# A change to a kernel

A Trainium2 kernel in raw Bass. Each change is traced through the code before it is run; then its result is given, and at the end why.

## The inputs

From the reference program:

~~~python
kernel_name = 'mk_adaln_ffn_d1_seqx_r2_1dd338'
~~~

The reference program's inputs, by name, type and shape:

~~~text
x: float32 [4, 1024, 512]
cond_512: float32 [4, 256]
L0_cond_W: float32 [1536, 512]
L0_cond_b: float32 [512]
L0_ffn_w1: float32 [2048, 512]
L0_ffn_b1: float32 [2048]
L0_ffn_w2: float32 [512, 2048]
L0_ffn_b2: float32 [512]
~~~

## The kernel

This version passes the check below. Parts that the changes do not touch are left out, as marked.

~~~python
from contextlib import ExitStack
import concourse.bass as bass
from concourse import mybir
ALU = mybir.AluOpType
ACT = mybir.ActivationFunctionType
AX = mybir.AxisListType
F32 = mybir.dt.float32
F32R = mybir.dt.float32r
BF16 = mybir.dt.bfloat16
I32 = mybir.dt.int32
I16 = mybir.dt.int16
I8 = mybir.dt.int8
U8 = mybir.dt.uint8
P = 128
TB = 512
EPS = 1e-8
LOWEST = -3.0e38
INT_EDGE = 2.0 ** 31
BANKS = 8
CONDB_AT, B1_AT = 64, 128
def adaln_quantized_ffn(nc, x, cond, cond_w, cond_b, w1, b1, w2, b2, out):
    B, S, D = x.shape
    C = cond.shape[1]
    F = w1.shape[0]
    T = B * S
    NB = T // TB
    KD = D // P
    FT = F // P
    TJ = TB // P
    KC = 2 * KD
    CK = C // P
    Q = P // 4
    SLOTS = NB // 2
    FQ = FT // 4
    WC = 4 * D
    HB = FT * TB
    assert S == 2 * TB and D == TB and F == WC and NB == 2 * B == 2 * KD and NB % 4 == 0
    x_blocks = x.rearrange("b s d -> (b s) d").rearrange("(n p j) d -> n p (j d)", p=P, j=TJ)
    out_blocks = out.rearrange("b s d -> (b s) d").rearrange("(n p j) d -> n p (j d)", p=P, j=TJ)
    cw_rows = cond_w.rearrange("(k p) o -> p k o", p=P)
    w1_chunks = w1.rearrange("(c j p) d -> c p j d", p=P, j=4)
    w2_chunks = w2.rearrange("(c p) f -> c p f", p=P)
    spill = nc.dram_tensor("hidden_spill", [SLOTS, P, HB], F32, kind="Internal").ap()
    with ExitStack() as ctx:
        def sb(name, shape, dt=F32, stack=ctx):
            return stack.enter_context(nc.sbuf_tensor(name, shape, dt))
        def sem(name):
            return ctx.enter_context(nc.semaphore(name))
        ident = sb("ident", [P, P])
        ident_bf = sb("ident_bf", [P, P], BF16)
        ones_row = sb("ones_row", [1, P])
        fold = sb("fold", [P, B])
        condb_col = sb("condb_col", [P, KD])
        b1_col = sb("b1_col", [P, FT])
        xsum = sb("xsum", [P, NB * KD])
        raw_max = sb("raw_max", [P, NB * KD])
        bias1 = sb("bias1", [P, KD, B])
        bias1_inv = sb("bias1_inv", [P, KD, B])
        top1 = sb("top1", [P, B, KD])
        col = sb("col", [P, 1])
        peak = sb("peak", [1, 1])
        s_in = sb("s_in", [P, 1])
        s_in_inv = sb("s_in_inv", [P, 1])
        wmax = sb("wmax", [P, 2, 4])
        winv = sb("winv", [P, 2, 4])
        sw1 = sb("sw1", [P, FT])
        sw2 = sb("sw2", [P, KD])
        s1 = sb("s1", [P, FT])
        s1_inv = sb("s1_inv", [P, FT])
        qb1 = sb("qb1", [P, FT])
        qb1_t = sb("qb1_t", [P, FT])
        qb1_i = sb("qb1_i", [P, FT], I32)
        hmax = sb("hmax", [P, FT])
        htop = sb("htop", [P, FT])
        s_h = sb("s_h", [P, 1])
        s_h_inv = sb("s_h_inv", [P, 1])
        s_quant = sb("s_quant", [P, FT])
        s2_b = sb("s2_b", [P, D])
        b2_b = sb("b2_b", [P, D])
        steps = sb("steps", [P, 2, 4, TB], I16)
        w1_t = sb("w1_t", [P, FT, KD, P], BF16)
        w2_t = sb("w2_t", [P, FT, D], BF16)
# ... lines 83 to 90 left out
        hidden = sb("hidden", [P, SLOTS * HB])
        raw = hidden[:, 2 * HB:4 * HB]
# ... lines 93 to 100 left out
        bias_in = rows[:, 0:(KD + CK) * Q].rearrange("p (k q) -> p k q", q=Q)
        act_q = pool_r[:, :].bitcast(BF16)
        x_res = pool_r
        w_in = pool_q[:, :].rearrange("p (b c) -> p b c", b=2)
        hid_q = [w1_t[:, :, :, :].rearrange("p f k q -> p f (k q)"),
                 pool_q[:, :].bitcast(BF16).rearrange("p (f t) -> p f t", t=TB)]
        bias_parts = steps[:, 0, 0:2, :].bitcast(F32).rearrange("p a b -> p (a b)")
        b2_tmp = steps[:, 1, 0:2, :].bitcast(F32).rearrange("p a b -> p (a b)")
        steps_u8 = steps[:, :, :, :].bitcast(U8).rearrange("p a b t -> p (a b t)")
        bank = [ctx.enter_context(nc.psum_tensor(f"bank{i}", [P, 512], F32)) for i in range(BANKS)]
        XT = bank[0:4]
        REL = bank[4:6]
        x0_landed = sem("x0_landed")
        x_landed = [sem("x_landed0"), sem("x_landed1")]
# ... lines 115 to 120 left out
        ident_ready = sem("ident_ready")
        dve_step = sem("dve_step")
        cols_turned = sem("cols_turned")
        cw_hi_ready = sem("cw_hi_ready")
# ... lines 125 to 127 left out
        lo_ready = sem("lo_ready")
        rel_done = sem("rel_done")
        rel_taken = sem("rel_taken")
        winv_ready = sem("winv_ready")
        sw_ready = sem("sw_ready")
        w_steps_ready = sem("w_steps_ready")
        w_bf_ready = sem("w_bf_ready")
        w_turned = sem("w_turned")
        cols_taken = sem("cols_taken")
        mean_ready = sem("mean_ready")
        bias_done = sem("bias_done")
        parts_ready = sem("parts_ready")
        top_ready = sem("top_ready")
        top_turned = sem("top_turned")
        peak_ready = sem("peak_ready")
        peak_spread = sem("peak_spread")
        s_in_ready = sem("s_in_ready")
        act_steps_ready = sem("act_steps_ready")
        first_act_ready = sem("first_act_ready")
        act_q_ready = sem("act_q_ready")
        sw2_spread = sem("sw2_spread")
        sw2_copied = sem("sw2_copied")
        h_done = sem("h_done")
        h_taken = sem("h_taken")
        spilled = [sem("spilled0"), sem("spilled1")]
        reloaded = [sem("reloaded0"), sem("reloaded1")]
        xres_landed = [sem("xres_landed0"), sem("xres_landed1")]
        s_quant_ready = sem("s_quant_ready")
        steps_ready = sem("steps_ready")
        first_hid_ready = sem("first_hid_ready")
        hid_ready = sem("hid_ready")
        y_done = sem("y_done")
# ... lines 160 to 166 left out
        def _(sp):
            def load_x(n, par):
                sp.dma_start(x_in[:, par, :, :].rearrange("p j d -> p (j d)"),
                             x_blocks[bass.ds(n, 1), :, :].rearrange("a p c -> (a p) c")
                             ).then_inc(x_landed[par], 16)
            def load_w(chunks, n, par):
                dst = w_in[:, par, :]
                src = chunks[bass.ds(n, 1)]
                if chunks is w1_chunks:
                    dst = dst.rearrange("p (j d) -> p j d", j=4)
                    src = src.rearrange("a p j d -> (a p) j d")
                else:
                    src = src.rearrange("a p f -> (a p) f")
                sp.dma_start(dst, src).then_inc(w_landed[par], 16)
            def load_half(h, landed):
                half = slice(h * TJ // 2, (h + 1) * TJ // 2)
                sp.dma_start(x_in[:, 0, half, :].rearrange("p j d -> p (j d)"),
                             x_blocks[0, :, half.start * D:half.stop * D]).then_inc(landed, 16)
            def load_cw(chunks):
                for k in chunks:
                    sp.dma_start(cw_in[:, k, :], cw_rows[:, k, :]).then_inc(cw_landed[k], 16)
# ... lines 188 to 200 left out
            def turn_w(n):
                sp.wait_ge(w_bf_ready, 1 + n + 1)
                if n < KD:
                    dst = w1_t[:, 4 * n:4 * n + 4, :, :].rearrange("p f k q -> p (f k) q")
                else:
                    dst = w2_t[:, :, (n - KD) * P:(n - KD + 1) * P]
                sp.dma_start_transpose(dst, w_bf).then_inc(w_turned, 16)
# ... lines 208 to 223 left out
            with sp.Fori(0, SLOTS // 2) as it:
                for par in range(2):
                    n = 2 * it + par
                    sp.wait_ge(spilled[par], 16 + 16 * FQ * it)
                    for q in range(FQ):
                        sp.wait_ge(h_taken, BANKS + FT * n + 4 * (q + 1))
                        sp.dma_start(
                            spill[bass.ds(n, 1), :, q * 4 * TB:(q + 1) * 4 * TB].rearrange("a p c -> (a p) c"),
                            hidden[:, bass.ds(n * HB + q * 4 * TB, 4 * TB)]).then_inc(spilled[par], 16)
            for i in range(SLOTS):
                sp.wait_ge(h_done, FT * (2 * i + 2))
# ... lines 235 to 238 left out
            def reload(n, it, par):
                sp.wait_ge(reloaded[par], 16 + 16 * FQ * it)
                for q in range(FQ):
                    sp.wait_ge(hid_ready, 2 + FQ * n + q + 1)
                    sp.dma_start(
                        hidden[:, bass.ds(n * HB + q * 4 * TB, 4 * TB)],
                        spill[bass.ds(n, 1), :, q * 4 * TB:(q + 1) * 4 * TB].rearrange("a p c -> (a p) c")
                    ).then_inc(reloaded[par], 16)
            def store(n, slot, blk, par):
                sp.wait_ge(y_taken, 2 + n + 1)
                sp.dma_start(out_blocks[bass.ds(blk, 1), :, :].rearrange("a p c -> (a p) c"),
                             x_res[:, bass.ds(slot * WC, WC)]).then_inc(stored[par], 16)
# ... lines 251 to 272 left out
        def _(pool):
            pool.memset(ident[:, :], 0.0).then_inc(zeroed, 1)
            pool.memset(ident_bf[:, :], 0.0).then_inc(zeroed, 1)
            pool.wait_ge(zeroed, 2)
            for m in (ident, ident_bf):
                pool.affine_select(out=m[:, :], in_=m[:, :], compare_op=ALU.not_equal, fill=1.0, base=0,
                                   pattern=[[-1, P]], channel_multiplier=1).then_inc(ident_ready, 1)
        @block.tensor
        def _(pe):
            pe.wait_ge(ident_ready, 2)
            def keep_warm(products, moving, free_bank):
                for _ in range(products):
                    pe.matmul(free_bank[:, 0:moving.shape[-1]], ident_bf[:, :], moving, start=True, stop=True)
            def turn_x(n, it, par):
                pe.wait_ge(x_landed[par], 16 * (it + 1))
                for k in range(KD):
                    pe.wait_ge(lo_ready, KD * (n - 1) + k + 1)
                    for j in range(TJ):
                        mm = pe.transpose(XT[k][:, j * P:(j + 1) * P], x_in[:, par, j, k * P:(k + 1) * P],
                                          ident[:, :])
                    mm.then_inc(x_turned, 1)
            def relation(n, par, ot):
                pe.wait_ge(rel_taken, KD * n + ot + 1)
                for k in range(KD):
                    if ot == 0:
                        pe.wait_ge(lo_ready, KD * n + k + 1)
                        pe.wait_ge(cw_lo_ready, k + 1)
                    for m, (w, v) in enumerate(((cw_hi, x_hi), (cw_hi, x_lo), (cw_lo, x_hi))):
                        mm = pe.matmul(REL[ot % 2][:, :], w[:, k, ot * P:(ot + 1) * P], v[:, par, k, :],
                                       start=(k == 0 and m == 0), stop=(k == KD - 1 and m == 2))
                mm.then_inc(rel_done, 1)
            for h, landed in enumerate((x0_landed, x_landed[0])):
                keep_warm((20, 9)[h], ident_bf[:, :], REL[0])
                pe.wait_ge(landed, 16)
                for k in range(KD):
# ... lines 308 to 310 left out
                    if h == 1:
                        mm.then_inc(x_turned, 1)
            pe.wait_ge(rows_landed, 48)
            turned = bank[7]
            for k in range(CK):
                pe.transpose(turned[:, k * B:(k + 1) * B], cond_rows[:, k, :], ident[0:B, 0:B])
            pe.transpose(turned[:, CONDB_AT:CONDB_AT + KD], condb_rows, ident[0:KD, 0:KD])
            pe.transpose(turned[:, B1_AT:B1_AT + FT], b1_rows, ident[0:FT, 0:FT]).then_inc(cols_turned, 1)
            with pe.Fori(0, NB // 2 - 1) as it:
                for par in range(2):
# ... lines 321 to 333 left out
            for k in range(KC):
                v = bias_in[:, k if k < KD else KD + (k - KD) % CK, :]
                mm = pe.matmul(XT[0][(k % 4) * Q:(k % 4 + 1) * Q, :], v, cw_rest[:, k, :],
                               start=(k < 4), stop=(k >= KC - 4))
            mm.then_inc(bias_done, 1)
            n = NB - 1
            for ot in range(2):
# ... lines 341 to 343 left out
            for k in range(KD):
                mm = pe.matmul(XT[3][:, k * B:(k + 1) * B], bias_parts[:, k * P:(k + 1) * P], fold[:, :],
                               start=True, stop=True)
            mm.then_inc(bias_done, 1)
            for ot in range(2, KD):
                relation(n, 1, ot)
            def spread_peak(count, moving, free_bank):
                pe.wait_ge(top_ready, count)
                pe.transpose(XT[0][0:1, 0:P], col[:, :], ident[:, :]).then_inc(top_turned, 1)
                keep_warm(2, moving, free_bank)
                pe.wait_ge(peak_ready, count)
                pe.matmul(XT[1][:, 0:1], ones_row[:, :], peak[:, :], start=True, stop=True
                          ).then_inc(peak_spread, 1)
            warm_w1 = w1_t[:, 0, :, :].rearrange("p k q -> p (k q)")
            pe.wait_ge(cols_taken, 1)
            pe.wait_ge(w_turned, 16 * KD)
            keep_warm(5, warm_w1, bank[6])
            spread_peak(1, warm_w1, bank[6])
            pe.wait_ge(sw_ready, NB)
            for k in range(KD):
                mm = pe.matmul(XT[2][:, k * P:(k + 1) * P], sw2[:, k:k + 1].to_broadcast([P, P]),
                               ident[:, :], start=True, stop=True)
            mm.then_inc(sw2_spread, 1)
            keep_warm(4, warm_w1, bank[6])
            pe.wait_ge(sw2_copied, 1)
            def product1(n, ft):
                pe.wait_ge(h_taken, FT * n + ft + 1)
                for k in range(KD):
                    mm = pe.matmul(bank[ft % BANKS][:, :], w1_t[:, ft, k, :],
                                   act_q[:, bass.ds(n * (KD * TB) + k * TB, TB)],
                                   start=(k == 0), stop=(k == KD - 1))
                mm.then_inc(h_done, 1)
            pe.wait_ge(h_taken, BANKS)
            for k in range(KD):
                pe.wait_ge(first_act_ready, k + 1)
                for ft in range(BANKS):
                    mm = pe.matmul(bank[ft][:, :], w1_t[:, ft, k, :], act_q[:, k * TB:(k + 1) * TB],
                                   start=(k == 0), stop=(k == KD - 1))
                    if k == KD - 1:
                        mm.then_inc(h_done, 1)
            for ft in range(BANKS, FT):
                product1(0, ft)
            for blocks in ((1, SLOTS), (SLOTS, NB)):
                with pe.Fori(*blocks) as n:
                    pe.wait_ge(act_q_ready, 1 + n + 1)
                    for ft in range(FT):
                        product1(n, ft)
            pe.wait_ge(h_taken, FT * (NB - 1) + BANKS + 11)
            pe.wait_ge(w_turned, 16 * NB)
            keep_warm(6, w2_t[:, 0, :], bank[2])
            spread_peak(2, w2_t[:, 0, :], bank[2])
            keep_warm(8, w2_t[:, 0, :], bank[2])
            pe.sem_inc(y_done, 1)
            def product2(n, par, tiles, first=False):
                for ft in range(FT):
                    if first and ft < 4:
                        pe.wait_ge(first_hid_ready, ft + 1)
                    elif ft % 4 == 0:
                        pe.wait_ge(hid_ready, 2 + FQ * n + ft // 4 + 1)
                    for j in tiles:
                        mm = pe.matmul(bank[TJ * par + j][:, :], hid_q[par][:, ft, j * P:(j + 1) * P],
                                       w2_t[:, ft, :], start=(ft == 0), stop=(ft == FT - 1))
                mm.then_inc(y_done, 1)
            for n in range(2):
                pe.wait_ge(y_taken, n + 1)
                product2(n, n, range(TJ), first=(n == 0))
            with pe.Fori(1, NB // 2 - 1) as it:
                for par in range(2):
# ... lines 412 to 415 left out
            pe.wait_ge(y_taken, NB - 1 + 1)
            for i, (j, y_bank, cols) in enumerate(last_pieces):
                if i == TJ:
                    pe.wait_ge(y_taken, NB + 1)
                for ft in range(FT):
                    if i == 0 and ft % 4 == 0:
                        pe.wait_ge(hid_ready, 2 + FQ * (NB - 1) + ft // 4 + 1)
                    mm = pe.matmul(y_bank[:, cols], hid_q[1][:, ft, j * P:(j + 1) * P], w2_t[:, ft, cols],
                                   start=(ft == 0), stop=(ft == FT - 1))
                mm.then_inc(y_done, 1)
        @block.scalar
        def _(act):
            def take_hi(n, par, chunks=range(KD)):
                for k in chunks:
                    act.wait_ge(x_turned, KD * n + k + 1)
                    act.activation(x_hi[:, par, k, :], XT[k][:, :], ACT.Copy,
                                   accum_out=xsum[:, bass.ds(n * KD + k, 1)]).then_inc(hi_ready, 1)
            def quantize_w(n, par, w2_rows):
                act.wait_ge(winv_ready, n + 1)
                act.wait_ge(w_bf_ready, 1 + n)
                for j in range(4):
                    s = 0 if w2_rows else j
                    act.activation(w_steps[:, j * D:(j + 1) * D], w_in[:, par, j * D:(j + 1) * D], ACT.Copy,
                                   scale=winv[:, par, s:s + 1]).then_inc(w_steps_ready, 1)
            act.sem_inc(act_q_ready, 2)
            act.sem_inc(act_steps_ready, SLOTS + 1)
            def take_cw(k):
                act.wait_ge(cw_landed[k], 16)
                act.activation(cw_hi[:, k, :], cw_in[:, k, :], ACT.Copy).then_inc(cw_hi_ready, 1)
            for k in range(KD // 2):
                take_cw(k)
            take_hi(0, 0, range(KD // 2))
            for k in range(KD // 2, KD):
                take_cw(k)
                take_hi(0, 0, [k])
            with act.Fori(0, KD // 2) as it:
                for par in range(2):
                    n = 2 * it + par
                    take_hi(n + 1, 1 - par)
                    quantize_w(n, par, False)
            for n in range(KD, NB):
                if n + 1 < NB:
                    take_hi(n + 1, (n + 1) % 2)
                quantize_w(n, n % 2, True)
            act.wait_ge(sw2_spread, 1)
            act.activation(s2_b[:, :], XT[2][:, :], ACT.Copy).then_inc(sw2_copied, 1)
            act.wait_ge(s_in_ready, 1)
            act.wait_ge(w_turned, 16 * NB)
            act_steps = steps_u8[:, 0:KD * TB]
            def quantize_act(n, b):
                act.wait_ge(act_q_ready, 1 + n)
                for k in range(KD):
                    ins = act.activation(act_steps[:, k * TB:(k + 1) * TB],
                                         raw[:, bass.ds((n * KD + k) * TB, TB)], ACT.Identity,
                                         scale=s_in_inv[:, 0:1], bias=bias1_inv[:, k, bass.ds(b, 1)])
                ins.then_inc(act_steps_ready, 1)
                act.wait_ge(act_steps_ready, SLOTS + 1 + n + 1)
                act.activation(act_q[:, bass.ds(n * (KD * TB), KD * TB)], act_steps, ACT.Copy
                               ).then_inc(act_q_ready, 1)
            quantize_act(1, 0)
            with act.Fori(1, B) as b:
                for par in range(2):
                    quantize_act(2 * b + par, b)
            def quantize_hidden(n, slot, q):
                act.wait_ge(hid_ready, FQ * n + q + 1)
                for f in range(4):
                    ft = 4 * q + f
                    ins = act.activation(steps[:, q % 2, f, :], hidden[:, bass.ds(slot * HB + ft * TB, TB)],
                                         ACT.Copy, scale=s_quant[:, ft:ft + 1])
                ins.then_inc(steps_ready, 1)
            act.wait_ge(s_quant_ready, 1)
            act.sem_inc(steps_ready, 1)
            for q in range(1, FQ):
                quantize_hidden(0, 0, q)
            for q in range(FQ):
                quantize_hidden(1, 1, q)
            with act.Fori(2, SLOTS) as slot:
                for q in range(FQ):
                    quantize_hidden(slot, slot, q)
            with act.Fori(0, SLOTS // 2) as it:
                for par in range(2):
                    slot = 2 * it + par
                    act.wait_ge(reloaded[par], 16 + 16 * FQ * (it + 1))
                    for q in range(FQ):
                        quantize_hidden(SLOTS + slot, slot, q)
        @block.vector
        def _(dve):
            done = [0]
            def step(ins):
                done[0] += 1
                ins.then_inc(dve_step, 1)
                dve.wait_ge(dve_step, done[0])
            def mark(ins):
                done[0] += 1
                ins.then_inc(dve_step, 1)
                return done[0]
            def take_lo(n, par, chunks=range(KD)):
                for k in chunks:
                    dve.wait_ge(hi_ready, KD * n + k + 1)
                    dve.tensor_tensor(x_lo[:, par, k, :], XT[k][:, :], x_hi[:, par, k, :].bitcast(F32),
                                      ALU.subtract).then_inc(lo_ready, 1)
            def take_relation(n, ot):
                dve.wait_ge(rel_done, KD * n + ot + 1)
                dve.tensor_scalar(raw[:, bass.ds((n * KD + ot) * TB, TB)], REL[ot % 2][:, :], 1.0, None,
                                  ALU.mult, ALU.max, accum_out=raw_max[:, bass.ds(n * KD + ot, 1)]
                                  ).then_inc(rel_taken, 1)
            def scale_w(n, it, par, w2_rows):
                base = done[0] + 2 * n
                cols = 1 if w2_rows else 4
                dve.wait_ge(w_landed[par], 16 * (it + 1))
                dve.tensor_reduce(wmax[:, par, 0:cols], w_in[:, par, :].rearrange("p (j d) -> p j d", j=cols),
                                  AX.X, ALU.max, apply_absolute_value=True).then_inc(dve_step, 1)
                dve.wait_ge(dve_step, base + 1)
                dve.tensor_scalar(wmax[:, par, 0:cols], wmax[:, par, 0:cols], EPS, 1.0 / 127.0, ALU.max, ALU.mult
                                  ).then_inc(dve_step, 1)
                dve.wait_ge(dve_step, base + 2)
                dve.tensor_copy(sw2[:, bass.ds(n - KD, 1)] if w2_rows else sw1[:, bass.ds(4 * n, 4)],
                                wmax[:, par, 0:cols]).then_inc(sw_ready, 1)
                dve.reciprocal(winv[:, par, 0:cols], wmax[:, par, 0:cols]).then_inc(winv_ready, 1)
            def cast_w(n):
                dve.wait_ge(w_steps_ready, 4 * (n + 1))
                dve.wait_ge(w_turned, 16 * n)
                dve.tensor_copy(w_bf, w_steps).then_inc(w_bf_ready, 1)
            step(dve.memset(ones_row[:, :], 1.0))
            step(dve.memset(hmax[:, :], LOWEST))
            step(dve.memset(raw_max[:, :], LOWEST))
            dve.sem_inc(rel_taken, 2)
            dve.sem_inc(w_bf_ready, 1)
            def take_cw_lo(k):
                dve.wait_ge(cw_landed[k], 16)
                dve.wait_ge(cw_hi_ready, k + 1)
                dve.tensor_tensor(cw_lo[:, k, :], cw_in[:, k, :], cw_hi[:, k, :].bitcast(F32), ALU.subtract
                                  ).then_inc(cw_lo_ready, 1)
# ... lines 549 to 561 left out
            step(dve.tensor_copy(condb_col[:, :], bank[7][:, CONDB_AT:CONDB_AT + KD]))
            dve.tensor_copy(b1_col[:, :], bank[7][:, B1_AT:B1_AT + FT]).then_inc(cols_taken, 1)
            def phase1_block(n, it, par, w2_rows, last, means=False):
                if last:
                    scale_w(n, it, par, w2_rows)
                    dve.wait_ge(bias_done, 1)
                    dve.tensor_copy(bias_parts, XT[0][:, :]).then_inc(parts_ready, 1)
                    take_relation(n, 0)
                else:
                    take_relation(n, 0)
                    scale_w(n, it, par, w2_rows)
                    take_lo(n + 1, 1 - par, range(KD - 1))
                take_relation(n, 1)
                if not last:
                    take_lo(n + 1, 1 - par, [KD - 1])
                if last:
                    cast_w(n)
                    done[0] += 2 * NB
                    dve.wait_ge(bias_done, 2)
                    for k in range(KD):
                        ins = dve.tensor_scalar(bias1[:, k, :], XT[3][:, k * B:(k + 1) * B],
                                                condb_col[:, k:k + 1], None, ALU.add)
                    step(ins)
                take_relation(n, 2)
                if not last:
                    cast_w(n)
                if last:
                    dve.wait_ge(rel_taken, 2 + NB * KD - 1)
                    step(dve.tensor_tensor(top1[:, :, :], by_batch[:, 0], by_batch[:, 1], ALU.max))
                    step(dve.tensor_tensor(top1[:, :, :], top1[:, :, :],
                                           bias1[:, :, :].rearrange("p k b -> p b k"), ALU.add))
                    step(dve.tensor_reduce(col[:, :], top1[:, :, :], AX.XY, ALU.max))
                elif means:
                    halves = xsum[:, :].rearrange("p (b h k) -> p h k b", h=2, k=KD)
                    dve.wait_ge(hi_ready, NB * KD)
                    dve.tensor_tensor(bias_in[:, 0:KD, 0:B], halves[:, 0], halves[:, 1], ALU.add
                                      ).then_inc(mean_ready, 1)
                    dve.wait_ge(mean_ready, 1)
                    dve.tensor_scalar(bias_in[:, 0:KD, 0:B], bias_in[:, 0:KD, 0:B], 1.0 / S, None, ALU.mult
                                      ).then_inc(mean_ready, 1)
                take_relation(n, 3)
            by_batch = raw_max[:, :].rearrange("p (b h k) -> p h b k", h=2, k=KD)
            with dve.Fori(0, KD // 2) as it:
                for par in range(2):
                    phase1_block(2 * it + par, it, par, False, False)
            for n in range(KD, NB - 1):
                phase1_block(n, n // 2, n % 2, True, False, means=(n == NB - 2))
            phase1_block(NB - 1, NB // 2 - 1, 1, True, True)
            def scale_of(count, scale, inverse):
                dve.wait_ge(top_turned, count)
                row = XT[0][0:1, 0:P]
                dve.tensor_scalar(row, row, 1.0 / 255.0, EPS / 255.0, ALU.mult, ALU.max, accum_out=peak[:, :]
                                  ).then_inc(peak_ready, 1)
                dve.wait_ge(peak_spread, count)
                inverted = mark(dve.reciprocal(inverse[:, :], XT[1][:, 0:1]))
                copied = mark(dve.tensor_copy(scale[:, :], XT[1][:, 0:1]))
                return inverted, copied
            n = NB - 1
            dve.wait_ge(rel_taken, 2 + NB * KD)
            dve.tensor_scalar(col[:, :], raw_max[:, NB * KD - 1:NB * KD], bias1[:, KD - 1, B - 1:B], col[:, 0:1],
                              ALU.add, ALU.max).then_inc(top_ready, 1)
            _, copied = scale_of(1, s_in, s_in_inv)
            dve.wait_ge(dve_step, copied)
            dve.sem_inc(h_taken, BANKS)
            for k in range(KD):
                step(dve.tensor_scalar(steps[:, 1, k, :], raw[:, k * TB:(k + 1) * TB], bias1[:, k, 0:1],
                                       s_in_inv[:, 0:1], ALU.add, ALU.mult))
                dve.tensor_scalar(act_q[:, k * TB:(k + 1) * TB], steps[:, 1, k, :], 0.0, 255.0,
                                  ALU.max, ALU.min).then_inc(first_act_ready, 1)
                if k == 0:
                    dve.tensor_scalar(bias1_inv[:, :, :], bias1[:, :, :], s_in_inv[:, 0:1], None, ALU.mult
                                      ).then_inc(s_in_ready, 1)
            dve.sem_inc(act_steps_ready, 1)
            def rounded(value, as_int, kept):
                step(dve.tensor_copy(as_int, value))
                step(dve.tensor_scalar(kept, value, -INT_EDGE, INT_EDGE, ALU.max, ALU.min))
                step(dve.tensor_tensor(value, value, kept, ALU.subtract))
                step(dve.tensor_tensor(value, value, as_int, ALU.add))
            step(dve.tensor_scalar(s1[:, :], sw1[:, :], s_in[:, 0:1], None, ALU.mult))
            step(dve.reciprocal(s1_inv[:, :], s1[:, :]))
            step(dve.tensor_tensor(qb1[:, :], b1_col[:, :], s1_inv[:, :], ALU.mult))
            rounded(qb1[:, :], qb1_i[:, :], qb1_t[:, :])
            def take_h(n, slot, spill_wait):
                if spill_wait is None:
                    dve.wait_ge(act_steps_ready, 1 + SLOTS * slot)
                else:
                    dve.wait_ge(*spill_wait)
                dve.wait_ge(h_taken, BANKS + FT * n)
                for ft in range(FT):
                    dve.wait_ge(h_done, FT * n + ft + 1)
                    dve.tensor_scalar(hidden[:, bass.ds(slot * HB + ft * TB, TB)], bank[ft % BANKS][:, :],
                                      qb1[:, ft:ft + 1], hmax[:, ft:ft + 1], ALU.add, ALU.max,
                                      accum_out=hmax[:, ft:ft + 1]).then_inc(h_taken, 1)
            with dve.Fori(0, SLOTS) as slot:
                take_h(slot, slot, None)
            dve.wait_ge(b2_landed, 16)
            dve.wait_ge(sw2_copied, 1)
            step(dve.reciprocal(b2_tmp, s2_b[:, :]))
            step(dve.tensor_tensor(b2_b[:, :], b2_b[:, :], b2_tmp, ALU.mult))
            with dve.Fori(0, SLOTS // 2) as it:
                for par in range(2):
                    slot = 2 * it + par
                    take_h(SLOTS + slot, slot, (spilled[par], 16 + 16 * FQ * (it + 1)))
            dve.wait_ge(h_taken, BANKS + FT * NB)
            step(dve.tensor_tensor(htop[:, :], hmax[:, :], s1[:, :], ALU.mult))
            dve.tensor_reduce(col[:, :], htop[:, :], AX.X, ALU.max).then_inc(top_ready, 1)
            inverted, copied = scale_of(2, s_h, s_h_inv)
            dve.sem_inc(hid_ready, 2)
            dve.wait_ge(dve_step, inverted)
            dve.tensor_scalar(s_quant[:, :], s1[:, :], s_h_inv[:, 0:1], None, ALU.mult
                              ).then_inc(s_quant_ready, 1)
            dve.wait_ge(s_quant_ready, 1)
            def cast_hidden(n, q, par):
                dve.wait_ge(steps_ready, FQ * n + q + 1)
                if q == 0:
                    dve.wait_ge(y_done, n)
                dve.tensor_scalar(hid_q[par][:, 4 * q:4 * q + 4, :], steps[:, q % 2, :, :], 0.0, 255.0,
                                  ALU.max, ALU.min).then_inc(hid_ready, 1)
            last_x = (SLOTS - 1) * WC
            def finish_last():
                for i, (j, y_bank, cols) in enumerate(last_pieces):
                    y, xs = y_bank[:, cols], x_res[:, last_x + j * D + cols.start:last_x + j * D + cols.stop]
                    dve.wait_ge(y_done, NB - 1 + 2 + i)
                    step(dve.tensor_tensor(y, y, s2_b[:, cols], ALU.mult))
                    dve.tensor_tensor(xs, xs, y, ALU.add).then_inc(y_taken, 1)
            def finish(n, par, slot, landed, casts=()):
                xs = [x_res[:, bass.ds(slot * WC + j * D, D)] for j in range(TJ)]
                ys = [bank[TJ * par + j][:, :] for j in range(TJ)]
                dve.wait_ge(xres_landed[par], landed)
                for j in range(TJ):
                    dve.tensor_tensor(xs[j], xs[j], b2_b[:, :], ALU.add).then_inc(sums_ready, 1)
                dve.wait_ge(y_done, n + 2)
                for j in range(TJ):
                    dve.tensor_tensor(ys[j], ys[j], s2_b[:, :], ALU.mult).then_inc(sums_ready, 1)
                for q in casts:
                    cast_hidden(n + 2, q, par)
                for j in range(TJ):
                    dve.wait_ge(sums_ready, 2 * TJ * n + TJ + j + 1)
                    ins = dve.tensor_tensor(xs[j], xs[j], ys[j], ALU.add)
                ins.then_inc(y_taken, 1)
            dve.sem_inc(y_taken, 1)
            for f in range(4):
                step(dve.tensor_scalar(steps[:, 0, f, :], hidden[:, f * TB:(f + 1) * TB], s_quant[:, f:f + 1],
                                       None, ALU.mult))
                dve.tensor_scalar(hid_q[0][:, f, :], steps[:, 0, f, :], 0.0, 255.0, ALU.max, ALU.min
                                  ).then_inc(first_hid_ready, 1)
            dve.wait_ge(first_hid_ready, 4)
            dve.sem_inc(hid_ready, 1)
            dve.wait_ge(dve_step, copied)
            cast_hidden(0, 1, 0)
            step(dve.tensor_scalar(s2_b[:, :], s2_b[:, :], s_h[:, 0:1], None, ALU.mult))
            step(dve.tensor_scalar(b2_b[:, :], b2_b[:, :], s_h_inv[:, 0:1], None, ALU.mult))
            cast_hidden(0, 2, 0)
            rounded(b2_b[:, :], bank[4][:, :].bitcast(I32), bank[5][:, :])
            dve.sem_inc(y_taken, 1)
            cast_hidden(0, 3, 0)
            step(dve.tensor_tensor(b2_b[:, :], b2_b[:, :], s2_b[:, :], ALU.mult))
            with dve.Fori(0, SLOTS // 2) as it:
                for par in range(2):
# ... lines 721 to 730 left out
            for j in range(TJ):
                xs = x_res[:, last_x + j * D:last_x + (j + 1) * D]
                x_summed = mark(dve.tensor_tensor(xs, xs, b2_b[:, :], ALU.add))
            dve.wait_ge(dve_step, x_summed)
            for q in range(2, FQ):
                cast_hidden(NB - 1, q, 1)
# ... lines 737 to 739 left out
_INS = ['x', 'cond_512', 'L0_cond_W', 'L0_cond_b', 'L0_ffn_w1', 'L0_ffn_b1', 'L0_ffn_w2', 'L0_ffn_b2']
def kernel(**inputs):
# ... lines 742 to 747 left out
    for name in _INS:
        a = _np.ascontiguousarray(inputs[name])
        arrays[f"in_{name}_dram"] = a
        args.append(nc.dram_tensor(f"in_{name}_dram", a.shape, _mybir.dt.from_np(a.dtype), kind="ExternalInput").ap())
    shape = inputs['x'].shape
    args.append(nc.dram_tensor("out_dram", shape, _mybir.dt.float32, kind="ExternalOutput").ap())
# ... lines 754 to 757 left out
~~~

## The check

Each version is built for the chip and then run in the instruction-level simulator with its race detector on. The run must end, and the outputs must be finite and agree with the reference within bounds. A version can fail by a data race, a semaphore race, a deadlock, NaN or inf, wrong values, a read of memory that it has not written, or a refusal by the build. The simulator fills memory that was never written with NaN and refuses most reads of bytes that still belong to an earlier tile.

## Change 1, to the kernel above

~~~diff
--- before.py
+++ after.py
@@ -33,6 +33,7 @@
     SLOTS = NB // 2
     FQ = FT // 4
     WC = 4 * D
+    HALF = TB // 2
     HB = FT * TB
     assert S == 2 * TB and D == TB and F == WC and NB == 2 * B == 2 * KD and NB % 4 == 0
     x_blocks = x.rearrange("b s d -> (b s) d").rearrange("(n p j) d -> n p (j d)", p=P, j=TJ)
@@ -48,7 +49,7 @@
             return ctx.enter_context(nc.semaphore(name))
         ident = sb("ident", [P, P])
         ident_bf = sb("ident_bf", [P, P], BF16)
-        ones_row = sb("ones_row", [1, P])
+        ones_col = sb("ones_col", [P, 1])
         fold = sb("fold", [P, B])
         condb_col = sb("condb_col", [P, KD])
         b1_col = sb("b1_col", [P, FT])
@@ -58,7 +59,6 @@
         bias1_inv = sb("bias1_inv", [P, KD, B])
         top1 = sb("top1", [P, B, KD])
         col = sb("col", [P, 1])
-        peak = sb("peak", [1, 1])
         s_in = sb("s_in", [P, 1])
         s_in_inv = sb("s_in_inv", [P, 1])
         wmax = sb("wmax", [P, 2, 4])
@@ -105,6 +105,7 @@
         hid_q = [w1_t[:, :, :, :].rearrange("p f k q -> p f (k q)"),
                  pool_q[:, :].bitcast(BF16).rearrange("p (f t) -> p f t", t=TB)]
         bias_parts = steps[:, 0, 0:2, :].bitcast(F32).rearrange("p a b -> p (a b)")
+        diag = steps[:, 1, 3, :].bitcast(F32)[:, 0:P]
         b2_tmp = steps[:, 1, 0:2, :].bitcast(F32).rearrange("p a b -> p (a b)")
         steps_u8 = steps[:, :, :, :].bitcast(U8).rearrange("p a b t -> p (a b t)")
         bank = [ctx.enter_context(nc.psum_tensor(f"bank{i}", [P, 512], F32)) for i in range(BANKS)]
@@ -138,12 +139,12 @@
         bias_done = sem("bias_done")
         parts_ready = sem("parts_ready")
         top_ready = sem("top_ready")
-        top_turned = sem("top_turned")
-        peak_ready = sem("peak_ready")
-        peak_spread = sem("peak_spread")
+        top_spread = sem("top_spread")
+        last_taken = sem("last_taken")
         s_in_ready = sem("s_in_ready")
         act_steps_ready = sem("act_steps_ready")
         first_act_ready = sem("first_act_ready")
+        s_h_ready = sem("s_h_ready")
         act_q_ready = sem("act_q_ready")
         sw2_spread = sem("sw2_spread")
         sw2_copied = sem("sw2_copied")
@@ -347,25 +348,21 @@
             mm.then_inc(bias_done, 1)
             for ot in range(2, KD):
                 relation(n, 1, ot)
-            def spread_peak(count, moving, free_bank):
+            def spread_top(count):
                 pe.wait_ge(top_ready, count)
-                pe.transpose(XT[0][0:1, 0:P], col[:, :], ident[:, :]).then_inc(top_turned, 1)
-                keep_warm(2, moving, free_bank)
-                pe.wait_ge(peak_ready, count)
-                pe.matmul(XT[1][:, 0:1], ones_row[:, :], peak[:, :], start=True, stop=True
-                          ).then_inc(peak_spread, 1)
+                pe.matmul(XT[0][:, 0:P], ones_col[:, 0:1].to_broadcast([P, P]), diag, start=True, stop=True
+                          ).then_inc(top_spread, 1)
             warm_w1 = w1_t[:, 0, :, :].rearrange("p k q -> p (k q)")
             pe.wait_ge(cols_taken, 1)
             pe.wait_ge(w_turned, 16 * KD)
-            keep_warm(5, warm_w1, bank[6])
-            spread_peak(1, warm_w1, bank[6])
+            keep_warm(4, warm_w1, bank[6])
+            spread_top(1)
             pe.wait_ge(sw_ready, NB)
             for k in range(KD):
-                mm = pe.matmul(XT[2][:, k * P:(k + 1) * P], sw2[:, k:k + 1].to_broadcast([P, P]),
+                mm = pe.matmul(bank[BANKS - 1][:, k * P:(k + 1) * P], sw2[:, k:k + 1].to_broadcast([P, P]),
                                ident[:, :], start=True, stop=True)
             mm.then_inc(sw2_spread, 1)
-            keep_warm(4, warm_w1, bank[6])
-            pe.wait_ge(sw2_copied, 1)
+            keep_warm(1, warm_w1, bank[6])
             def product1(n, ft):
                 pe.wait_ge(h_taken, FT * n + ft + 1)
                 for k in range(KD):
@@ -374,11 +371,18 @@
                                    start=(k == 0), stop=(k == KD - 1))
                 mm.then_inc(h_done, 1)
             pe.wait_ge(h_taken, BANKS)
-            for k in range(KD):
-                pe.wait_ge(first_act_ready, k + 1)
+            for h in range(2):
+                pe.wait_ge(first_act_ready, h + 1)
+                for ft in range(BANKS):
+                    if h == 0 and ft == BANKS - 1:
+                        pe.wait_ge(sw2_copied, 1)
+                    pe.matmul(bank[ft][:, h * HALF:(h + 1) * HALF], w1_t[:, ft, 0, :],
+                              act_q[:, h * HALF:(h + 1) * HALF], start=True, stop=False)
+            for k in range(1, KD):
+                pe.wait_ge(first_act_ready, k + 2)
                 for ft in range(BANKS):
                     mm = pe.matmul(bank[ft][:, :], w1_t[:, ft, k, :], act_q[:, k * TB:(k + 1) * TB],
-                                   start=(k == 0), stop=(k == KD - 1))
+                                   start=False, stop=(k == KD - 1))
                     if k == KD - 1:
                         mm.then_inc(h_done, 1)
             for ft in range(BANKS, FT):
@@ -391,16 +395,18 @@
             pe.wait_ge(h_taken, FT * (NB - 1) + BANKS + 11)
             pe.wait_ge(w_turned, 16 * NB)
             keep_warm(6, w2_t[:, 0, :], bank[2])
-            spread_peak(2, w2_t[:, 0, :], bank[2])
-            keep_warm(8, w2_t[:, 0, :], bank[2])
+            spread_top(2)
+            keep_warm(5, w2_t[:, 0, :], bank[2])
             pe.sem_inc(y_done, 1)
             def product2(n, par, tiles, first=False):
                 for ft in range(FT):
-                    if first and ft < 4:
-                        pe.wait_ge(first_hid_ready, ft + 1)
-                    elif ft % 4 == 0:
+                    if first and 0 < ft < 4:
+                        pe.wait_ge(first_hid_ready, ft + 2)
+                    elif not (first and ft == 0) and ft % 4 == 0:
                         pe.wait_ge(hid_ready, 2 + FQ * n + ft // 4 + 1)
                     for j in tiles:
+                        if first and ft == 0 and j % 2 == 0:
+                            pe.wait_ge(first_hid_ready, j // 2 + 1)
                         mm = pe.matmul(bank[TJ * par + j][:, :], hid_q[par][:, ft, j * P:(j + 1) * P],
                                        w2_t[:, ft, :], start=(ft == 0), stop=(ft == FT - 1))
                 mm.then_inc(y_done, 1)
@@ -457,8 +463,11 @@
                 if n + 1 < NB:
                     take_hi(n + 1, (n + 1) % 2)
                 quantize_w(n, n % 2, True)
+            act.wait_ge(rel_done, NB * KD)
+            act.activation(raw[:, (NB * KD - 1) * TB:NB * KD * TB], REL[1][:, :], ACT.Copy).then_inc(last_taken, 1)
             act.wait_ge(sw2_spread, 1)
-            act.activation(s2_b[:, :], XT[2][:, :], ACT.Copy).then_inc(sw2_copied, 1)
+            act.activation(s2_b[:, :], bank[BANKS - 1][:, :], ACT.Copy).then_inc(sw2_copied, 1)
+            act.wait_ge(last_taken, 1)
             act.wait_ge(s_in_ready, 1)
             act.wait_ge(w_turned, 16 * NB)
             act_steps = steps_u8[:, 0:KD * TB]
@@ -483,6 +492,8 @@
                     ins = act.activation(steps[:, q % 2, f, :], hidden[:, bass.ds(slot * HB + ft * TB, TB)],
                                          ACT.Copy, scale=s_quant[:, ft:ft + 1])
                 ins.then_inc(steps_ready, 1)
+            act.wait_ge(s_h_ready, 1)
+            act.activation(s_quant[:, :], s1[:, :], ACT.Copy, scale=s_h_inv[:, 0:1]).then_inc(s_quant_ready, 1)
             act.wait_ge(s_quant_ready, 1)
             act.sem_inc(steps_ready, 1)
             for q in range(1, FQ):
@@ -536,7 +547,7 @@
                 dve.wait_ge(w_steps_ready, 4 * (n + 1))
                 dve.wait_ge(w_turned, 16 * n)
                 dve.tensor_copy(w_bf, w_steps).then_inc(w_bf_ready, 1)
-            step(dve.memset(ones_row[:, :], 1.0))
+            step(dve.memset(ones_col[:, :], 1.0))
             step(dve.memset(hmax[:, :], LOWEST))
             step(dve.memset(raw_max[:, :], LOWEST))
             dve.sem_inc(rel_taken, 2)
@@ -591,6 +602,7 @@
                     step(dve.tensor_tensor(top1[:, :, :], top1[:, :, :],
                                            bias1[:, :, :].rearrange("p k b -> p b k"), ALU.add))
                     step(dve.tensor_reduce(col[:, :], top1[:, :, :], AX.XY, ALU.max))
+                    return
                 elif means:
                     halves = xsum[:, :].rearrange("p (b h k) -> p h k b", h=2, k=KD)
                     dve.wait_ge(hi_ready, NB * KD)
@@ -608,27 +620,27 @@
                 phase1_block(n, n // 2, n % 2, True, False, means=(n == NB - 2))
             phase1_block(NB - 1, NB // 2 - 1, 1, True, True)
             def scale_of(count, scale, inverse):
-                dve.wait_ge(top_turned, count)
-                row = XT[0][0:1, 0:P]
-                dve.tensor_scalar(row, row, 1.0 / 255.0, EPS / 255.0, ALU.mult, ALU.max, accum_out=peak[:, :]
-                                  ).then_inc(peak_ready, 1)
-                dve.wait_ge(peak_spread, count)
-                inverted = mark(dve.reciprocal(inverse[:, :], XT[1][:, 0:1]))
-                copied = mark(dve.tensor_copy(scale[:, :], XT[1][:, 0:1]))
-                return inverted, copied
-            n = NB - 1
-            dve.wait_ge(rel_taken, 2 + NB * KD)
-            dve.tensor_scalar(col[:, :], raw_max[:, NB * KD - 1:NB * KD], bias1[:, KD - 1, B - 1:B], col[:, 0:1],
-                              ALU.add, ALU.max).then_inc(top_ready, 1)
-            _, copied = scale_of(1, s_in, s_in_inv)
-            dve.wait_ge(dve_step, copied)
-            dve.sem_inc(h_taken, BANKS)
-            for k in range(KD):
-                step(dve.tensor_scalar(steps[:, 1, k, :], raw[:, k * TB:(k + 1) * TB], bias1[:, k, 0:1],
+                dve.tensor_scalar(diag, ident[:, :], col[:, 0:1], None, ALU.mult).then_inc(top_ready, 1)
+                dve.wait_ge(top_spread, count)
+                all_tops = XT[0][:, 0:P]
+                step(dve.tensor_scalar(all_tops, all_tops, 1.0 / 255.0, EPS / 255.0, ALU.mult, ALU.max,
+                                       accum_out=scale[:, :]))
+                step(dve.reciprocal(inverse[:, :], scale[:, :]))
+            dve.wait_ge(rel_done, NB * KD)
+            step(dve.tensor_scalar(bias_parts, REL[1][:, :], bias1[:, KD - 1, B - 1:B], col[:, 0:1],
+                                   ALU.add, ALU.max, accum_out=col[:, :]))
+            scale_of(1, s_in, s_in_inv)
+            for i, (k, cols) in enumerate([(0, slice(0, HALF)), (0, slice(HALF, TB))]
+                                          + [(k, slice(0, TB)) for k in range(1, KD)]):
+                at = slice(k * TB + cols.start, k * TB + cols.stop)
+                step(dve.tensor_scalar(steps[:, 1, k, cols], raw[:, at], bias1[:, k, 0:1],
                                        s_in_inv[:, 0:1], ALU.add, ALU.mult))
-                dve.tensor_scalar(act_q[:, k * TB:(k + 1) * TB], steps[:, 1, k, :], 0.0, 255.0,
+                dve.tensor_scalar(act_q[:, at], steps[:, 1, k, cols], 0.0, 255.0,
                                   ALU.max, ALU.min).then_inc(first_act_ready, 1)
-                if k == 0:
+                if i == 0:
+                    dve.wait_ge(last_taken, 1)
+                    dve.sem_inc(h_taken, BANKS)
+                if i == 1:
                     dve.tensor_scalar(bias1_inv[:, :, :], bias1[:, :, :], s_in_inv[:, 0:1], None, ALU.mult
                                       ).then_inc(s_in_ready, 1)
             dve.sem_inc(act_steps_ready, 1)
@@ -664,13 +676,10 @@
                     take_h(SLOTS + slot, slot, (spilled[par], 16 + 16 * FQ * (it + 1)))
             dve.wait_ge(h_taken, BANKS + FT * NB)
             step(dve.tensor_tensor(htop[:, :], hmax[:, :], s1[:, :], ALU.mult))
-            dve.tensor_reduce(col[:, :], htop[:, :], AX.X, ALU.max).then_inc(top_ready, 1)
-            inverted, copied = scale_of(2, s_h, s_h_inv)
+            step(dve.tensor_reduce(col[:, :], htop[:, :], AX.X, ALU.max))
+            scale_of(2, s_h, s_h_inv)
+            dve.sem_inc(s_h_ready, 1)
             dve.sem_inc(hid_ready, 2)
-            dve.wait_ge(dve_step, inverted)
-            dve.tensor_scalar(s_quant[:, :], s1[:, :], s_h_inv[:, 0:1], None, ALU.mult
-                              ).then_inc(s_quant_ready, 1)
-            dve.wait_ge(s_quant_ready, 1)
             def cast_hidden(n, q, par):
                 dve.wait_ge(steps_ready, FQ * n + q + 1)
                 if q == 0:
@@ -700,14 +709,13 @@
                     ins = dve.tensor_tensor(xs[j], xs[j], ys[j], ALU.add)
                 ins.then_inc(y_taken, 1)
             dve.sem_inc(y_taken, 1)
-            for f in range(4):
-                step(dve.tensor_scalar(steps[:, 0, f, :], hidden[:, f * TB:(f + 1) * TB], s_quant[:, f:f + 1],
-                                       None, ALU.mult))
-                dve.tensor_scalar(hid_q[0][:, f, :], steps[:, 0, f, :], 0.0, 255.0, ALU.max, ALU.min
+            for f, cols in [(0, slice(0, HALF)), (0, slice(HALF, TB))] + [(f, slice(0, TB)) for f in range(1, 4)]:
+                step(dve.tensor_scalar(steps[:, 0, f, cols], hidden[:, f * TB + cols.start:f * TB + cols.stop],
+                                       s1[:, f:f + 1], s_h_inv[:, 0:1], ALU.mult, ALU.mult))
+                dve.tensor_scalar(hid_q[0][:, f, cols], steps[:, 0, f, cols], 0.0, 255.0, ALU.max, ALU.min
                                   ).then_inc(first_hid_ready, 1)
-            dve.wait_ge(first_hid_ready, 4)
+            dve.wait_ge(first_hid_ready, 5)
             dve.sem_inc(hid_ready, 1)
-            dve.wait_ge(dve_step, copied)
             cast_hidden(0, 1, 0)
             step(dve.tensor_scalar(s2_b[:, :], s2_b[:, :], s_h[:, 0:1], None, ALU.mult))
             step(dve.tensor_scalar(b2_b[:, :], b2_b[:, :], s_h_inv[:, 0:1], None, ALU.mult))
~~~

### Trace

1. Hunks in order.
- `HALF = 256` is added. `ones_row` [1,P] becomes `ones_col` [P,1], and `peak` goes.
- `diag` is the first 128 fp32 of `steps[:, 1, 3, :]`.
- Semaphores `top_turned`, `peak_ready` and `peak_spread` go. `top_spread`, `last_taken` and `s_h_ready` come.
- PE: `spread_top` does one matmul into bank 0. The sw2 spread moves from bank 2 to bank 7, and its wait on `sw2_copied` moves.
- PE: block 0, k=0 is split into two column halves of banks 0-7. Later k run with `start=False`.
- PE: product2 for the first block waits per half.
- ACT: copies REL[1] to the last chunk of `raw`, reads bank 7 for `s2_b`, and computes `s_quant`.
- DVE: the last relation take is replaced by a reduction straight from REL[1]. `scale_of` is rewritten. The first casts are split into halves.

2. Constants: D=512, KD=4, NB=8, FT=16, BANKS=8, FQ=4, Q=32, SLOTS=4. One bank is 512 fp32, which is 2 KiB per partition.

3. Does `spread_top` compute the max? `diag = ident * col`, and the matmul with an all-ones stationary operand gives out[m,n] = sum over p of diag[p,n] = col[n]. Each row holds all 128 tops. The `tensor_scalar` with mult then max and `accum_out=scale` reduces by max, as the removed `peak` line did. `ones_col` is written by a stepped memset on every partition. The ordering chain to PE is `top_ready`, emitted after it on DVE.

4. Does `diag` overlap live bytes? It starts at byte 7168 of the 8192 in `steps`. `bias_parts` is bytes 0-2047, `b2_tmp` is 4096-6143, and `act_steps` is 0-2047. On first use, DVE overwrites steps[1,3] only at k=3, after `top_spread` 1. On second use, ACT writes steps[1,...] for q=1 only after `s_h_ready`, which follows `top_spread` 2. No overlap is live there. Whether `w_steps` or `w_bf` share these bytes is in left-out lines.

5. Last relation: n=7, ot=3 uses REL[1], bank 5. PE's `relation` waits `rel_taken` 32, which is 2 initial plus 30 takes. The early `return` leaves 31 takes, so 33 in total. The one printed wait for 34 was removed. The `top1` step sees `raw_max` entry 31 still at LOWEST, which is finite. DVE's reduction then adds bias1 to REL[1] and takes the max against `col`. The value is the same as before.

6. Who reads REL[1] now?
ACT: `act.wait_ge(rel_done, NB * KD)`, then an activation reading `REL[1]`. DVE: `dve.wait_ge(rel_done, NB * KD)`, then `tensor_scalar` reading `REL[1]`. Both wait for 32, and nothing orders one against the other. `last_taken` is waited for by DVE only later, at i==0. These are two reads of one bank in the same quadrants. The Trainium skill's PSUM page says ScalarE-read with VectorE-read on one bank and quadrant raises the collision error and mostly returns wrong data. PE's last relation takes 12 matmuls, so both engines can plausibly be waiting already. Read against read is not an ordinary data race, and whether the race detector reports it cannot be settled from the printed lines. It is a real risk.

7. Is the bank-5 reuse by PE ordered? `h_taken` gets BANKS after DVE has read REL[1] (stepped) and after `last_taken` 1. Both readers are done before PE's `wait_ge(h_taken, BANKS)` passes.

8. Bank 7: the sw2 spread follows `cols_taken` 1, so DVE's reads of bank 7 are over. ACT reads it and increments `sw2_copied`. PE waits for that before ft=7 at h=0. ACT does not wait for `s_in_ready` before this copy, so no cycle appears. DVE's wait on `last_taken` depends only on ACT's copy after `rel_done` 32 and the weight work. No deadlock shows.

9. The first product, traced in PSUM.
`for h in range(2): ... pe.matmul(bank[ft][:, h * HALF:(h + 1) * HALF], ..., start=True, stop=False)`.
- h=0, ft=0: `start=True`. Bits of the whole of bank 0 are cleared in four quadrants, and columns 0-255 are written with their bits set.
- h=0, ft=1..7 do the same to their own banks.
- h=1, ft=0: `start=True` again in bank 0, output columns 256-511.
Does this leave columns 0-255 marked? The PSUM page says a `first_mm` matmul clears the bits over the whole 2 KiB bank on the written quadrants, whichever bytes it writes. So the bits of columns 0-255 become clear while their data stay. Columns 256-511 are set.
- k=1, ft=0: `start=False` over `bank[ft][:, :]`. Columns 256-511 accumulate. Columns 0-255 find a clear bit and are overwritten with the k=1 product alone, and the bit is set.
- k=2 and k=3 accumulate on both halves.
At `h_done`, columns 0-255 of banks 0-7 hold k=1+2+3, and the k=0 term is lost. No later line restores it.

10. Contrast with other packed groups. The bias product uses `start=(k < 4)` on four row ranges of 32 partitions, one quadrant each, so the starts do not clear one another. The `bank[7]` and sw2 pieces never accumulate. Only the new split puts two opening starts on the same quadrants before an accumulation.

11. Effect: for block 0, 256 of 512 tokens and hidden tiles 0-7 of 16 lose a quarter of the contraction. The activations are clipped to 0..255, and the lost term, a quarter of the contraction, is large. `take_h` adds `qb1` and takes the max, feeding both `hidden` and `hmax`. A changed `hmax` could also shift the global scale. The values stay finite.

12. `first_act_ready` counts: the halves give 1 and 2, and k=1,2,3 give 3,4,5. PE waits `k + 2` = 3,4,5. The counts match. The DVE `tensor_scalar` between steps reads `bias1` and `s_in_inv`, both stepped.

13. First hidden casts: counts 1,2 for f=0 and 3,4,5 for f=1..3. PE waits 1 at j=0 and 2 at j=2, then ft+2 = 3,4,5. Tiles j=0,1 lie in columns 0-255. Here each j has its own bank, so the starts do not interact. DVE waits for 5 before `sem_inc(hid_ready)`.

14. `s_quant` moves to ACT. `s_h_ready` follows the stepped reciprocal, and ACT waits `s_quant_ready` before use. DVE now uses `s1` and `s_h_inv` directly. `s_h` is stepped, so dropping the `copied` wait is sound.

15. Weighing: by the PSUM page, the lost k=0 term in step 9 is met on every schedule and gives finite wrong numbers on a chip. The concurrent reads of bank 5 come earlier in time, but whether they are reported is open. The forecast is wrong values, with the bank conflict as the second candidate.

Verdict before the run: it gives wrong values (chance of passing: 6 in 100).

### Result

The version failed with a data race.

~~~text
PsumBankConflict: PSUM bank conflict (core 0): Activation READ(bank5) and the earlier DVE READ(bank5) both use PSUM bank 5, partitions 0-31, and nothing orders them: the earlier instruction is DVE instruction #126 and engine Activation is only synchronized with DVE instructions through #116.
Prior Instruction I-2903 : DVE TensorScalarPtr wait:S[rel_done]>=32 out=[dt.float32@steps_set:[[2048, 128], [1, 512]], dt.float32@col_set:[[1, 128], [1, 1]]] in=[dt.float32@bank5_set:[[512, 128], [1, 512]], dt.float32@bias1_set+15:[[16, 128], [1, 1]], dt.float32@col_set:[[1, 128], [1, 1]]] op0=AluOpType.add reverse0=False op1=AluOpType.max reverse1=False apply_transpose=False is_tensor_scalar_addr=False is_scalar_tensor_tensor=False is_tensor_tensor_scan=False negate_second_output=False  update:S[dve_step]++1
Current Instruction I-1928 : ACT Activation wait:S[rel_done]>=32 out=[dt.float32@hidden_set+32256:[[32768, 128], [1, 512]]] in=[dt.float32@bank5_set:[[512, 128], [1, 512]], 0, 1, 0] func=ActivationFunctionType.Copy  update:S[last_taken]++1
~~~

## Trying a fix

Step 6 found it: DVE I-2903 and ACT I-1928 both read bank 5 after `rel_done` >= 32, mutually unordered. ACT must follow the stepped DVE reduction; `top_ready` 1 marks that point without delaying DVE. Step 9's second `start=True`, the hidden fault, must also go.

~~~diff
--- before.py
+++ after.py
@@ -378,5 +378,5 @@
                         pe.wait_ge(sw2_copied, 1)
                     pe.matmul(bank[ft][:, h * HALF:(h + 1) * HALF], w1_t[:, ft, 0, :],
-                              act_q[:, h * HALF:(h + 1) * HALF], start=True, stop=False)
+                              act_q[:, h * HALF:(h + 1) * HALF], start=(h == 0), stop=False)
             for k in range(1, KD):
                 pe.wait_ge(first_act_ready, k + 2)
@@ -465,4 +465,5 @@
                 quantize_w(n, n % 2, True)
             act.wait_ge(rel_done, NB * KD)
+            act.wait_ge(top_ready, 1)
             act.activation(raw[:, (NB * KD - 1) * TB:NB * KD * TB], REL[1][:, :], ACT.Copy).then_inc(last_taken, 1)
             act.wait_ge(sw2_spread, 1)
~~~

`top_ready` 1 follows the completed reduction, so ACT's read of bank 5 comes after DVE's. DVE reaches `last_taken` only after issuing that increment, so no cycle appears, and the second increment follows ACT's wait. With one start per bank, the second half finds clear bits and overwrites, while the first half keeps its k=0 term. The remaining risk is an alias in left-out lines, such as bytes shared with `diag`; passing is likelier than not. Chance of passing: 77 in 100.

The patched version passed the check.

The pass confirms both hunks together; neither ran alone, so the runs do not show that the `start` hunk was needed, and no chip ran it. ACT's wait cures the conflict, but `top_ready` also covers the `diag` product, one instruction past the read. "without delaying DVE" is not shown: DVE gains no wait of its own, but the `last_taken` that it waits for at `i == 0` now follows `top_ready`. The `diag` alias was a guess at left-out lines.

## Why change 1 failed

The Trainium skill's PSUM page decides it: accesses by two engines to one bank and quadrant at the same time collide, reads included. The wait of both engines on `rel_done`, their common producer, does not order the two reads against each other. In the printed lines before the change, `take_relation` was the only reader of a relation in `REL[1]`, so no second reader needed ordering.

A chip would be harmed when the reads overlap: the page gives error 1004 and mostly wrong reader data. The chip case is not run.

The trace in hindsight. Step 6 found the exact pair and the missing order, then left it open: "Read against read is not an ordinary data race, and whether the race detector reports it cannot be settled". The result shows that the check does report such a pair, as a PSUM bank conflict under data race.

Step 15 then ranked wrong values first, although it placed the bank 5 reads earlier in time. The message rests on the missing order between the two reads, so the report did not need an actual overlap.

The second fault, in step 9, holds by the `first_mm` rule: the h=1 start clears the bits of columns 0-255. The failing run stopped before showing it, so its effect is not run. The patched version has `start=(h == 0)` and does not have it.

To carry over. When a change makes two of TensorE, ScalarE and VectorE access one PSUM bank in the same 32-partition quadrant, look for a chain of waits, direct or through another engine, that puts one access after the other. A shared wait on the producing matmul does not order two readers against each other, and two reads count as a conflict.
